# A change to a kernel

A Trainium2 kernel in raw Bass. Each change is traced through the code before it is run; then its result is given, and at the end why.

## The inputs

From the reference program:

~~~python
kernel_name = 'mk_seq_postln_d1_jaxref_r4_7e9052'
~~~

The reference program's inputs, by name, type and shape:

~~~text
L0_attn_x: float32 [8, 1024, 256]
L0_attn_Wq: float32 [256, 256]
L0_attn_bq: float32 [256]
L0_attn_Wk: float32 [256, 256]
L0_attn_bk: float32 [256]
L0_attn_Wv: float32 [256, 256]
L0_attn_bv: float32 [256]
L0_attn_Wo: float32 [256, 256]
L0_attn_bo: float32 [256]
L0_attn_gamma: float32 [256]
L0_attn_beta: float32 [256]
L0_ffn_w_gate: float32 [704, 256]
L0_ffn_w_up: float32 [704, 256]
L0_ffn_w_down: float32 [256, 704]
~~~

## The kernel

This version passes the check below. Parts that the changes do not touch are left out, as marked.

~~~python
from contextlib import ExitStack
import concourse.bass as bass
from concourse import mybir
F32 = mybir.dt.float32
F32R = mybir.dt.float32r
F16 = mybir.dt.float16
BF16 = mybir.dt.bfloat16
U16 = mybir.dt.uint16
U32 = mybir.dt.uint32
I32 = mybir.dt.int32
ALU = mybir.AluOpType
ACT = mybir.ActivationFunctionType
AX = mybir.AxisListType
P = 128
BLK = 16
HD = 16
EPS_K = 1e-6
EPS_LN = 1e-5
SCALE_MIN = 1e-12
NUDGE = 1.0 + 2.0 ** -21
F16_ONE = 2.0 ** -14
ROUND_HALF = 0x100
ROUND_MASK = 0xFE00
def after(eng, sem, count):
    if not (isinstance(count, int) and count <= 0):
        eng.wait_ge(sem, count)
def build(nc, x, Wq, bq, Wk, bk, Wv, bv, Wo, bo, gamma, beta, w_gate, w_up, w_down, out):
    B, S, D = x.shape
    I = w_gate.shape[0]
    KT = D // P
    TPB = S // P
    T = B * TPB
    HALF = TPB // 2
    LAG = 4
    STEPS = 6
    NP = TPB // 2
    IH = I // 2
    VW = D + I
    VB, VC = VW // BLK, 8
    DB, IB = D // BLK, I // BLK
    XC = D // P
    HC = VC - XC
    assert (D, TPB) == (256, 8) and I == 704
    x_rows = x.rearrange("b (p j) d -> (b p) (j d)", j=TPB)
    out_rows = out.rearrange("b (p j) d -> (b p) (j d)", j=TPB)
    with ExitStack() as ctx:
        def sb(name, shape, dt=F32):
            return ctx.enter_context(nc.sbuf_tensor(name, shape, dt))
        def sem(name):
            return ctx.enter_context(nc.semaphore(name))
# ... lines 51 to 67 left out
        ARENA = 16960
        arena = sb("arena", [P, ARENA])
        at = [0]
        def take(words):
            at[0] += words
            assert at[0] <= ARENA, at[0]
            return arena[:, at[0] - words:at[0]]
        xin = take(TPB * D).rearrange("p (j d) -> p j d", d=D)
        vb = take(3 * 2 * D).rearrange("p (r j c) -> p r j c", r=3, j=2)
        kexp = take(2 * D).rearrange("p (j c) -> p j c", j=2)
        krelu = take(2 * D).rearrange("p (j c) -> p j c", j=2)
        ksq = take(2 * D)
        kf = take(2 * 2 * D).rearrange("p (s n) -> p s n", s=2)
        khat = take(2 * 2 * D).rearrange("p (s j c) -> p s j c", s=2, j=2)
        kvt = take(KT * P).rearrange("p (m d) -> p m d", m=KT)
        qexp = take(2 * 512).rearrange("p (s n) -> p s n", s=2)
        qrelu = take(2 * 512).rearrange("p (s n) -> p s n", s=2)
        ssq, klog, kseed, ku, kv_ = (take(32) for _ in range(5))
        knorm = take(64).rearrange("p (s n) -> p s n", s=2)
        kept_from = at[0]
        qfT = take(KT * S).rearrange("p (m n) -> p m n", m=KT)
        mo = take(KT * D).rearrange("p (m d) -> p m d", m=KT)
        at_y1 = at[0]
        y1 = take(2 * 2 * D).rearrange("p (s j d) -> p s j d", s=2, j=2)
        z1 = take(2 * D).rearrange("p (j d) -> p j d", j=2)
        w1 = take(2 * 2 * D).rearrange("p (s j d) -> p s j d", s=2, j=2)
        xbeta = take(TPB * D).rearrange("p (j d) -> p j d", d=D)
        st1, st2 = (take(12).rearrange("p (j n) -> p j n", j=2) for _ in range(2))
        mv1, mv2 = (take(4).rearrange("p (j n) -> p j n", j=2) for _ in range(2))
        ve1, rstd1, nmr1, ve2 = (take(2) for _ in range(4))
        rstd2, nmr2 = (take(4).rearrange("p (s j) -> p s j", s=2) for _ in range(2))
        at[0] = 0
        am, sn, s14, inv = (take(2 * VB).rearrange("p (s n) -> p s n", s=2) for _ in range(4))
        vy = take(2 * VW).rearrange("p (s n) -> p s n", s=2)
        vq = take(VW).rearrange("p (s n) -> p s n", s=2)
        va = take(2 * VC * P).rearrange("p (s n) -> p s n", s=2)
        gact = take(2 * IH).rearrange("p (s n) -> p s n", s=2)
        h = take(2 * I).rearrange("p (s n) -> p s n", s=2)
        r3 = take(2 * D).rearrange("p (s d) -> p s d", s=2)
        ob = take(2 * 2 * D).rearrange("p (s j d) -> p s j d", s=2, j=2)
        st3 = take(12).rearrange("p (s n) -> p s n", s=2)
        mv3 = take(4).rearrange("p (s n) -> p s n", s=2)
        ve3, rstd3, nmean3, nmr3 = (take(2) for _ in range(4))
        assert at[0] <= kept_from
        scratch = resid[:, :, :, :].rearrange("p t g e -> p (t g e)")
        NW = 2 * I * D // P + D * I // P
        wraw, wy, wa = (scratch[:, i * NW:(i + 1) * NW] for i in range(3))
        wqn = scratch[:, 3 * NW:3 * NW + NW // 2].bitcast(F16)
        o = 3 * NW + NW // 2
        wkv_st = scratch[:, o:o + KT * 2 * D].rearrange("p (k n) -> p k n", k=KT)
# ... lines 118 to 121 left out
        wam, wsn, ws14, winv = wsmall
        rows_st = w1.rearrange("p s j d -> p (s j d)")[0:2, 0:3 * D + P]
        def halves(y):
            return y.bitcast(BF16).rearrange("p (n two) -> p n two", two=2)[:, :, 1]
        def blocks(a):
            return a.rearrange("p (g e) -> p g e", e=BLK)
        def each(a):
            return a.unsqueeze(2).broadcast_to([P, a.shape[1], BLK])
        xT_hi, xT_lo = (a[:, :].rearrange("p (k n) -> p k n", k=KT) for a in (actT_hi, actT_lo))
        vT_hi, vT_lo = (a[:, :].rearrange("p (s c n) -> p s c n", s=2, c=VC) for a in (actT_hi, actT_lo))
        def f32(a):
            return a.bitcast(F32)
        ps = [ctx.enter_context(nc.psum_tensor(f"bank{i}", [P, 512], F32)) for i in range(8)]
        consts_in, watt_in, wffn_in = sem("consts_in"), sem("watt_in"), sem("wffn_in")
        consts_set, small_set = sem("consts_set"), sem("small_set")
        watt_hi, watt_lo = sem("watt_hi"), sem("watt_lo")
        w_amax, w_nudged, w_scale_s, w_scaled, w_f16, w_half, w_rounded, w_deq, mask_s = (
            sem(n) for n in ("w_amax", "w_nudged", "w_scales", "w_scaled", "w_f16", "w_half", "w_rounded", "w_deq", "mask"))
        wT_ps, wT_hi, wT_lo = sem("wT_ps"), sem("wT_hi"), sem("wT_lo")
        x_in = [sem(f"x_in{i}") for i in range(2)]
        xT_ps, xT_hi_s, xT_lo_s = sem("xT_ps"), sem("xT_hi_done"), sem("xT_lo_done")
        rows_in, rows_st_s, rows_hi_s, rows_lo_s, rows_s = sem("rows_in"), sem("rows_whole"), sem("rows_hi"), sem("rows_lo"), sem("rows_done")
        kv_ps, v_s, k_act, k_feat, k_sq, k_ssq, k_log, k_seed, k_u, k_v, k_norm, k_hat, kv_acc = (
            sem(n) for n in ("kv_ps", "v_copied", "k_act", "k_feat", "k_sq", "k_ssq", "k_log", "k_seed", "k_u",
                             "k_v", "k_norm", "k_hat", "kv_acc"))
        kvt_s, mo_ps, mo_sb = sem("kvt_done"), sem("mo_ps"), sem("mo_sb")
        q_ps, q_act, q_feat = sem("q_ps"), sem("q_act"), sem("q_feat")
        x_plus = sem("x_plus")
        o_ps, y1_s, st1_s, mv1_s, ve1_s, rstd1_s, nmr1_s, z1_s, zg_s, w1_s = (
            sem(n) for n in ("o_ps", "y1_done", "st1_done", "mv1_done", "ve1_done", "rstd1_done", "nmr1_done", "z1_done",
                             "zg_done", "w1_done"))
        st2_s, mv2_s, ve2_s, rstd2_s, nmr2_s, x1_s = (
            sem(n) for n in ("st2_done", "mv2_done", "ve2_done", "rstd2_done", "nmr2_done", "x1_done"))
        phase_a = sem("phase_a")
        am_s, sn_s, scale_s, scaled, f16_s, half_s, round_s, deq_s, pad_s = (
            sem(n) for n in ("amax", "nudged", "scales", "scaled", "f16", "half", "rounded", "dequantised", "pad"))
        vT_ps, vT_hi_s, vT_lo_s = sem("vT_ps"), sem("vT_hi"), sem("vT_lo")
        gu_ps, g_act, h_s = sem("gu_ps"), sem("g_act"), sem("h_done")
        dn_ps, r3_s, st3_s, mv3_s, ve3_s, rstd3_s, nmean3_s, nmr3_s, ob_s = (
            sem(n) for n in ("dn_ps", "r3_done", "st3_done", "mv3_done", "ve3_done", "rstd3_done", "nmean3_done",
                             "nmr3_done", "ob_done"))
        stored = [sem(f"stored{i}") for i in range(2)]
        GU_TILES = 2 * I // P
        DW = KT * I
        CH = [(0, DW), (DW, DW + 6 * D), (DW + 6 * D, NW)]
        WG = []
# ... lines 168 to 175 left out
        W_BANKS = (2, 3, 6, 7)
        def wg_view(g):
            _, cols, hi, _ = WG[g]
            v = ps[W_BANKS[g % 4]][:, 0:len(cols) * P]
            return v if len(hi.shape) == 2 else v.rearrange("p (k n) -> p k n", n=P)
        def there(t):
            return not isinstance(t, int) or 0 <= t < T
        def joint(n):
            return there(n) or there(n - LAG)
        def columns(n):
            return 0 if there(n) else D, VW if there(n - LAG) else D
        def chunks(n):
            return 0 if there(n) else XC, VC if there(n - LAG) else XC
        def bank_chunks(n):
            c0, c1 = chunks(n)
            return [(ps[4 + a // 4][:, a % 4 * P:(a % 4 + b - a) * P].rearrange("p (k n) -> p k n", n=P), a, b)
                    for a, b in ((c0, min(c1, 4)), (4, c1)) if a < b]
        block = ctx.enter_context(nc.Block())
        @block.sync
        def _(sp):
            for hf in range(2):
                sp.dma_start(xin[:, hf * HALF:(hf + 1) * HALF, :],
                             x_rows[0:P, hf * HALF * D:(hf + 1) * HALF * D]).then_inc(x_in[hf], 16)
            sp.dma_start(wkv_st[:, :, 0:D], Wk.rearrange("(k p) n -> p k n", p=P)).then_inc(watt_in, 16)
            sp.dma_start(wkv_st[:, :, D:2 * D], Wv.rearrange("(k p) n -> p k n", p=P)).then_inc(watt_in, 16)
            sp.dma_start(wq_st, Wq.rearrange("(k p) n -> p k n", p=P)).then_inc(watt_in, 16)
            gu = wraw[:, DW:NW].rearrange("p (i d) -> p i d", d=D)
            whole, part = I // P, I % P
            sp.dma_start(gu[:, 0:whole, :], w_gate[0:whole * P, :].rearrange("(i p) d -> p i d", p=P)).then_inc(wffn_in, 16)
            sp.dma_start(gu[0:part, whole, :], w_gate[whole * P:I, :]).then_inc(wffn_in, 16)
            sp.dma_start(gu[part:P, whole, :], w_up[0:P - part, :]).then_inc(wffn_in, 16)
            sp.dma_start(gu[:, whole + 1:GU_TILES, :],
                         w_up[P - part:I, :].rearrange("(i p) d -> p i d", p=P)).then_inc(wffn_in, 16)
            sp.dma_start(wraw[:, 0:DW].rearrange("p (n c) -> p n c", n=KT),
                         w_down.rearrange("(n p) c -> p n c", p=P)).then_inc(wffn_in, 16)
            with sp.Fori(0, B - 1) as b:
                t0 = b * TPB
                for hf in range(2):
                    sp.wait_ge(xT_ps, t0 + (HALF * (hf + 1)))
                    sp.wait_ge(x_plus, t0 + (HALF * (hf + 1)))
                    sp.dma_start(xin[:, hf * HALF:(hf + 1) * HALF, :],
                                 x_rows[bass.ds(b * P + P, P), hf * HALF * D:(hf + 1) * HALF * D]
                                 ).then_inc(x_in[hf], 16)
            with sp.Fori(0, B) as b:
                t0 = b * TPB
                for r in range(NP):
                    sp.wait_ge(ob_s, t0 + (2 * r + 2))
                    sp.dma_start(out_rows[bass.ds(b * P, P), r * 2 * D:(r + 1) * 2 * D],
                                 ob[:, r % 2, :, :].rearrange("p j d -> p (j d)")).then_inc(stored[r % 2], 16)
            for i in range(2):
                sp.wait_ge(stored[i], 16 * T // 4)
        @block.tensor
        def _(pe):
            def split_product(dst, stat, mov, n, begun=False):
                for k in range(n):
                    (sh, sl), (mh, ml) = stat(k), mov(k)
                    nc.tensor.matmul(dst, sl, mh, start=(k == 0 and not begun), stop=False)
                    nc.tensor.matmul(dst, sh, ml, start=False, stop=False)
                    last = nc.tensor.matmul(dst, sh, mh, start=False, stop=(k == n - 1))
                return last
            def x_transpose(t0, r):
                for j in (2 * r, 2 * r + 1):
                    if j % HALF == 0:
                        pe.wait_ge(x_in[j // HALF], t0 * 2 + 16)
                    after(pe, xT_lo_s, t0 + (j - 1))
                    for k in range(KT):
                        last = nc.tensor.transpose(ps[j % 2][:, k * P:(k + 1) * P], xin[:, j, k * P:(k + 1) * P],
                                                   ident[:, :])
                    last.then_inc(xT_ps, 1)
            def kv_project(t0, r):
                for j in (2 * r, 2 * r + 1):
                    pe.wait_ge(xT_lo_s, t0 + (j + 1))
                    after(pe, k_act, t0 + 2 * r)
                    after(pe, v_s, t0 + 2 * r)
                    c = slice(j * P, (j + 1) * P)
                    nc.tensor.matmul(ps[2 + j % 2][:, :], rows[:, 3 * D:], rows[:, 0:2 * D], start=True, stop=False)
                    split_product(ps[2 + j % 2][:, :], lambda k: (xT_hi[:, k, c], xT_lo[:, k, c]),
                                  lambda k: (wkv_hi[:, k, :], wkv_lo[:, k, :]), KT, begun=True).then_inc(kv_ps, 1)
            def kv_accumulate(t0, r):
                pe.wait_ge(k_hat, t0 + (2 * r + 2))
                if r == 0:
                    after(pe, kvt_s, t0)
                for jj in range(2):
# ... lines 259 to 275 left out
            def kv_out(t0):
                for m in range(KT):
                    pe.wait_ge(kvt_s, t0 + (4 * (m + 1)))
                    pe.wait_ge(q_act, t0 + (6 + 2 * m))
                    nc.tensor.matmul(ps[6 + m][:, 0:D], kvt[:, m, :], wo_sb[:, m, :],
                                     start=True, stop=True).then_inc(mo_ps, 4)
            def attend(t0, r):
                for j in (2 * r, 2 * r + 1):
                    if j == 0:
                        pe.wait_ge(mo_sb, t0 + TPB)
                    if j % HALF == 0:
                        pe.wait_ge(q_feat, t0 + (HALF * (j // HALF + 1)))
                    if j >= 2:
                        pe.wait_ge(y1_s, t0 + (j - 1))
# ... lines 290 to 293 left out
                    last.then_inc(o_ps, 1)
            def batch(t0, new=True, old=True, more=True):
                for s in range(STEPS):
                    if new and s < NP:
                        kv_project(t0, s)
                    if new and s < 2:
                        x_transpose(t0, s + 2)
                    if old and s < NP:
                        attend(t0 - TPB, s)
                    if new and s >= NP:
                        q_project(t0, s - NP)
                    if new and s >= 2:
                        kv_accumulate(t0, s - 2)
                if more:
                    x_transpose(t0 + TPB, 0)
                if new:
                    kv_out(t0)
                if more:
                    x_transpose(t0 + TPB, 1)
# ... lines 313 to 316 left out
            pe.wait_ge(rows_s, 2)
            batch(0, old=False)
            pe.wait_ge(k_act, TPB)
            pe.wait_ge(v_s, TPB)
# ... lines 321 to 377 left out
        def _(act):
# ... lines 379 to 394 left out
            def w_f16_chunk(c):
                a, b = CH[c]
                act.wait_ge(w_scaled, c + 1)
                nc.scalar.activation(wqn[:, a:b], halves(wy[:, a:b]), ACT.Copy, scale=F16_ONE).then_inc(w_f16, 1)
            def x_high(t0, r):
                for j in (2 * r, 2 * r + 1):
                    act.wait_ge(xT_ps, t0 + (j + 1))
                    nc.scalar.activation(xT_hi[:, :, j * P:(j + 1) * P],
                                         ps[j % 2][:, 0:D].rearrange("p (k n) -> p k n", k=KT),
                                         ACT.Copy).then_inc(xT_hi_s, 1)
            def k_maps(t0, r, jj):
                act.wait_ge(kv_ps, t0 + (2 * r + jj + 1))
                nc.scalar.activation(kexp[:, jj, :], ps[2 + jj][:, 0:D], ACT.Exp)
                nc.scalar.activation(krelu[:, jj, :], ps[2 + jj][:, 0:D], ACT.Relu).then_inc(k_act, 1)
            def k_squares(t0, r):
                act.wait_ge(k_feat, t0 + (2 * r + 2))
                nc.scalar.activation(ksq, kf[:, r % 2, :], ACT.Square).then_inc(k_sq, 2)
            def k_seeds(t0, r):
                act.wait_ge(k_ssq, t0 + (2 * r + 2))
                nc.scalar.activation(klog, ssq, ACT.Ln, bias=eps_k[:, :]).then_inc(k_log, 2)
                act.wait_ge(k_log, t0 + (2 * r + 2))
                nc.scalar.activation(kseed, klog, ACT.Exp, scale=-0.5).then_inc(k_seed, 2)
            def q_maps(t0, u):
                act.wait_ge(q_ps, t0 + (2 * (u + 1)))
                after(act, q_feat, t0 + (2 * (u - 1)))
                b = bq_c[:, u % KT:u % KT + 1]
                nc.scalar.activation(qexp[:, u % 2, :], ps[6 + u % 2][:, :], ACT.Exp, bias=b)
                nc.scalar.activation(qrelu[:, u % 2, :], ps[6 + u % 2][:, :], ACT.Relu, bias=b).then_inc(q_act, 2)
            def ln1_apply(t0, r):
                act.wait_ge(nmr1_s, t0 + (2 * r + 2))
                for jj in range(2):
                    last = nc.scalar.activation(z1[:, jj, :], y1[:, r % 2, jj, :], ACT.Identity,
                                                scale=rstd1[:, jj:jj + 1], bias=nmr1[:, jj:jj + 1])
                last.then_inc(z1_s, 2)
            def ln2_apply(t0, r):
                act.wait_ge(nmr2_s, t0 + (2 * r + 2))
                for jj in range(2):
                    nc.scalar.activation(resid[:, bass.ds(t0 + (2 * r + jj), 1), :, :].rearrange("p t g e -> p (t g e)"),
                                         w1[:, r % 2, jj, :], ACT.Identity, scale=rstd2[:, r % 2, jj:jj + 1],
                                         bias=nmr2[:, r % 2, jj:jj + 1]).then_inc(x1_s, 1)
            def batch(t0, new=True, old=True, more=True, weights=False):
                u0 = t0 - TPB
                for s in range(STEPS):
                    if new and s < NP:
                        k_maps(t0, s, 0)
                    if new and s < NP:
                        k_maps(t0, s, 1)
                    if new and 0 <= s - 1 < NP:
                        k_seeds(t0, s - 1)
                    if new and s < 2:
                        x_high(t0, s + 2)
                    if new and s >= NP:
                        q_maps(t0, 2 * (s - NP))
                        q_maps(t0, 2 * (s - NP) + 1)
                    if more and s == STEPS - 1:
                        x_high(t0 + TPB, 0)
                    if old and 3 <= s < STEPS - 1:
                        ln2_apply(u0, s - 3)
                    if old and 0 <= s - 1 < NP:
                        ln1_apply(u0, s - 1)
                    if new and s < NP:
                        k_squares(t0, s)
                    if not new:
                        begin(s)
                    if weights and 0 <= s - 2 < len(CH):
                        w_f16_chunk(s - 2)
                if new:
                    for m in range(KT):
                        act.wait_ge(mo_ps, t0 + (4 * (m + 1)))
                        nc.scalar.activation(mo[:, m, :], ps[6 + m][:, 0:D], ACT.Copy).then_inc(mo_sb, 4)
                if more:
                    x_high(t0 + TPB, 1)
                if old:
                    ln2_apply(u0, 2)
                    ln2_apply(u0, 3)
            first_highs()
            batch(0, old=False, weights=True)
            for g, (_, _, hi, _) in enumerate(WG):
                act.wait_ge(wT_ps, g + 1)
                nc.scalar.activation(hi, wg_view(g), ACT.Copy).then_inc(wT_hi, 1)
# ... lines 475 to 479 left out
            def to_f16(n, s):
                a, b = columns(n)
                act.wait_ge(scaled, n + 1)
                after(act, deq_s, n - 1)
                nc.scalar.activation(vq[:, s, :].bitcast(F16)[:, a:b], halves(vy[:, s, a:b]), ACT.Copy,
                                     scale=F16_ONE).then_inc(f16_s, 1)
# ... lines 486 to 493 left out
            def silu(t, half):
                act.wait_ge(gu_ps, 2 * t + (half + 1))
                after(act, h_s, 2 * t + (half - 1))
                nc.scalar.activation(gact[:, half, :], ps[2 * half][:, 0:IH], ACT.Silu).then_inc(g_act, 1)
# ... lines 498 to 515 left out
            def begin(s):
                if s == 1:
                    act.wait_ge(phase_a, 4)
                    to_f16(0, 0)
                elif s == 2:
                    to_f16(1, 1)
                elif s == 3:
                    high(0, 0)
                    to_f16(2, 0)
# ... lines 525 to 533 left out
        def _(dve):
# ... lines 535 to 538 left out
            def first_lows():
                dve.wait_ge(rows_in, 4 * 16)
                dve.wait_ge(small_set, 4)
                nc.vector.tensor_tensor(rows_st[:, 2 * D:3 * D], rows_st[:, 2 * D:3 * D], beta_b[0:2, :],
                                        ALU.subtract).then_inc(rows_st_s, 1)
                x_low(0, 0)
                dve.wait_ge(rows_hi_s, 1)
                nc.vector.tensor_tensor(rows[:, 0:3 * D], rows_st[:, 0:3 * D], f32(rows_hi[:, 0:3 * D]),
                                        ALU.subtract).then_inc(rows_lo_s, 1)
                nc.vector.tensor_copy(rows[:, 3 * D:], f32(rows_hi[:, 3 * D:])).then_inc(rows_s, 1)
                dve.wait_ge(rows_lo_s, 1)
                nc.vector.tensor_copy(rows[0:1, 0:3 * D], f32(rows_hi[0:1, 0:3 * D])).then_inc(rows_s, 1)
                x_low(0, 1)
                for i, (lo, hi, st) in enumerate(((wkv_lo, wkv_hi, wkv_st), (wq_lo, wq_hi, wq_st))):
                    dve.wait_ge(watt_hi, i + 1)
                    nc.vector.tensor_tensor(lo[:, :, :], st, f32(hi[:, :, :]), ALU.subtract).then_inc(watt_lo, 1)
            def scales_of(a, sn_, s14_, inv_, sem_sn, sem_sc, v):
                nc.vector.tensor_scalar(sn_, a, NUDGE / 6.0, SCALE_MIN * NUDGE, ALU.mult, ALU.max).then_inc(sem_sn, 1)
                nc.vector.tensor_scalar(s14_, a, 1.0 / 6.0 / F16_ONE, SCALE_MIN / F16_ONE, ALU.mult, ALU.max)
                dve.wait_ge(sem_sn, v)
                nc.vector.reciprocal(inv_, sn_).then_inc(sem_sc, 1)
            def half_up(q, sem_half, sem_round, v):
                nc.vector.tensor_scalar(q, q, ROUND_HALF, None, ALU.add).then_inc(sem_half, 1)
                dve.wait_ge(sem_half, v)
                nc.vector.tensor_scalar(q, q, ROUND_MASK, None, ALU.bitwise_and).then_inc(sem_round, 1)
# ... lines 564 to 570 left out
            def w_round(c):
                dve.wait_ge(w_f16, c + 1)
                half_up(wqn[:, CH[c][0]:CH[c][1]].bitcast(U16), w_half, w_rounded, c + 1)
            def x_low(t0, r):
                for j in (2 * r, 2 * r + 1):
                    c = slice(j * P, (j + 1) * P)
                    dve.wait_ge(xT_hi_s, t0 + (j + 1))
                    nc.vector.tensor_tensor(xT_lo[:, :, c], ps[j % 2][:, 0:D].rearrange("p (k n) -> p k n", k=KT),
                                            f32(xT_hi[:, :, c]), ALU.subtract).then_inc(xT_lo_s, 1)
            def v_copy(t0, r, jj):
                if r == 3:
                    dve.wait_ge(kv_acc, t0 + 2)
                dve.wait_ge(k_act, t0 + (2 * r + jj + 1))
                nc.vector.tensor_copy(vb[:, r % 3, jj, :], ps[2 + jj][:, D:2 * D]).then_inc(v_s, 1)
            def k_features(t0, r):
                dve.wait_ge(k_act, t0 + (2 * r + 2))
                after(dve, k_hat, t0 + (2 * r - 2))
                nc.vector.scalar_tensor_tensor(out=kf[:, r % 2, :], in0=kexp.rearrange("p j c -> p (j c)"), scalar=1.0,
                                               in1=krelu.rearrange("p j c -> p (j c)"), op0=ALU.min,
                                               op1=ALU.add).then_inc(k_feat, 2)
            def k_sums(t0, r):
                dve.wait_ge(k_sq, t0 + (2 * r + 2))
                after(dve, k_norm, t0 + 2 * r)
                nc.vector.tensor_reduce(ssq, ksq.rearrange("p (g e) -> p g e", e=HD), AX.X, ALU.add).then_inc(k_ssq, 2)
            def k_newton(t0, r, part):
                v = t0 + (2 * r + 2)
                if part == 0:
                    dve.wait_ge(k_seed, v)
                    nc.vector.scalar_tensor_tensor(out=ku, in0=ssq, scalar=EPS_K, in1=kseed, op0=ALU.add,
                                                   op1=ALU.mult).then_inc(k_u, 2)
                elif part == 1:
                    dve.wait_ge(k_u, v)
                    nc.vector.scalar_tensor_tensor(out=kv_, in0=ku, scalar=-0.5, in1=kseed, op0=ALU.mult,
                                                   op1=ALU.mult).then_inc(k_v, 2)
                else:
                    dve.wait_ge(k_v, v)
                    nc.vector.scalar_tensor_tensor(out=knorm[:, r % 2, :], in0=kv_, scalar=1.5, in1=kseed, op0=ALU.add,
                                                   op1=ALU.mult).then_inc(k_norm, 2)
            def q_features(t0, u):
                dve.wait_ge(q_act, t0 + (2 * (u + 1)))
                nc.vector.scalar_tensor_tensor(out=qfT[:, u % KT, (u // KT) * 512:(u // KT + 1) * 512],
                                               in0=qexp[:, u % 2, :], scalar=1.0, in1=qrelu[:, u % 2, :],
                                               op0=ALU.min, op1=ALU.add).then_inc(q_feat, 2)
            def ln1_sum(t0, r):
                for jj in range(2):
                    j = 2 * r + jj
                    dve.wait_ge(o_ps, t0 + (j + 1))
                    if jj == 0:
                        dve.wait_ge(x_plus, t0 + (2 * r + 2))
                    nc.vector.tensor_tensor(y1[:, r % 2, jj, :], ps[6 + j % 2][:, 0:D], xbeta[:, j, :],
                                            ALU.add).then_inc(y1_s, 1)
            def ln_stats(t0, r, y, st, s_y, s_st):
                dve.wait_ge(s_y, t0 + (2 * r + 2))
                for jj in range(2):
                    nc.vector.bn_stats(st[:, jj, :], y[:, r % 2, jj, :]).then_inc(s_st, 1)
            def ln_means(t0, r, st, mv, s_st, s_mv):
                dve.wait_ge(s_st, t0 + (2 * r + 2))
                nc.vector.nop(nofuse=True)
                for jj in range(2):
                    nc.vector.bn_aggr(mv[:, jj, :], st[:, jj, :]).then_inc(s_mv, 1)
            def add_eps(t0, r, mv, eps, ve, s_mv, s_ve):
                dve.wait_ge(s_mv, t0 + (2 * r + 2))
                nc.vector.tensor_scalar(ve, mv[:, :, 1], eps, None, ALU.add).then_inc(s_ve, 2)
            def shift(t0, r, mv, rstd, nmr, s_rstd, s_nmr):
                dve.wait_ge(s_rstd, t0 + (2 * r + 2))
                nc.vector.scalar_tensor_tensor(out=nmr, in0=mv[:, :, 0], scalar=-1.0, in1=rstd, op0=ALU.mult,
                                               op1=ALU.mult).then_inc(s_nmr, 2)
            def ln2_shift(t0, r):
                shift(t0, r, mv2, rstd2[:, r % 2, :], nmr2[:, r % 2, :], rstd2_s, nmr2_s)
            def batch(t0, new=True, old=True, more=True, weights=False):
                u0 = t0 - TPB
                for s in range(STEPS):
                    ln1, ln2, newton = old and s < NP, old and 2 <= s < STEPS - 1, new and 0 <= s - 1 < NP
                    if newton:
                        k_sums(t0, s - 1)
                    if new and s < NP:
                        v_copy(t0, s, 0)
                        v_copy(t0, s, 1)
                    if old and 0 < s < NP:
                        shift(u0, s - 1, mv1, rstd1, nmr1, rstd1_s, nmr1_s)
                    if old and 3 <= s < STEPS - 1:
                        ln2_shift(u0, s - 3)
                    if new and s < NP:
                        k_features(t0, s)
                    if newton:
                        k_newton(t0, s - 1, 0)
                    if ln2:
                        ln_stats(u0, s - 2, w1, st2, w1_s, st2_s)
                    if new and s < 2:
                        x_low(t0, s + 2)
                    if ln1:
                        ln1_sum(u0, s)
                    if newton:
                        k_newton(t0, s - 1, 1)
                    if ln2:
                        ln_means(u0, s - 2, st2, mv2, st2_s, mv2_s)
                    if ln1:
                        ln_stats(u0, s, y1, st1, y1_s, st1_s)
                    if newton:
                        k_newton(t0, s - 1, 2)
                    if ln1:
                        ln_means(u0, s, st1, mv1, st1_s, mv1_s)
                    if ln2:
                        add_eps(u0, s - 2, mv2, EPS_LN, ve2, mv2_s, ve2_s)
                    if ln1:
                        add_eps(u0, s, mv1, EPS_K, ve1, mv1_s, ve1_s)
                    if old and s == NP:
                        shift(u0, s - 1, mv1, rstd1, nmr1, rstd1_s, nmr1_s)
                    if new and s >= NP:
                        q_features(t0, 2 * (s - NP))
                    if new and s == STEPS - 1:
                        dve.wait_ge(kv_acc, t0 + TPB)
                        for m in range(KT):
                            nc.vector.tensor_tensor(kvt[:, m, :], ps[4 + m][:, 0:P], headmask[:, :],
                                                    ALU.mult).then_inc(kvt_s, 4)
                    if new and s >= NP:
                        q_features(t0, 2 * (s - NP) + 1)
                    if not new:
                        begin(s)
                    if weights and s < len(CH):
                        w_scales(s)
                    if weights and 0 <= s - 3 < len(CH):
                        w_round(s - 3)
                if more:
                    x_low(t0 + TPB, 0)
                if old:
                    ln2_shift(u0, 2)
                    ln_stats(u0, 3, w1, st2, w1_s, st2_s)
                    ln_means(u0, 3, st2, mv2, st2_s, mv2_s)
                    add_eps(u0, 3, mv2, EPS_LN, ve2, mv2_s, ve2_s)
                if more:
                    x_low(t0 + TPB, 1)
                if old:
                    ln2_shift(u0, 3)
            first_lows()
            dve.wait_ge(consts_set, 4)
            batch(0, old=False, weights=True)
            for g, (_, _, hi, lo) in enumerate(WG):
                dve.wait_ge(wT_hi, g + 1)
                nc.vector.tensor_tensor(lo, wg_view(g), f32(hi), ALU.subtract).then_inc(wT_lo, 1)
            with dve.Fori(1, B - 1) as b:
                batch(b * TPB)
            batch(T - TPB, more=False)
            nc.vector.drain().then_inc(phase_a, 1)
            def x1(t):
                return resid[:, bass.ds(t, 1), :, :]
            def amax_x(n, s):
                after(dve, scale_s, n - 1)
                nc.vector.tensor_reduce(am[:, s, 0:DB], x1(n).rearrange("p t g e -> p (t g) e"), AX.X, ALU.max,
                                        apply_absolute_value=True).then_inc(am_s, 1 if there(n - LAG) else 2)
            def amax_h(n, s):
                after(dve, scale_s, n - 1)
                dve.wait_ge(h_s, 2 * n - (2 * LAG - 2))
                nc.vector.tensor_reduce(am[:, s, DB:VB], blocks(h[:, s, :]), AX.X, ALU.max,
                                        apply_absolute_value=True).then_inc(am_s, 1 if there(n) else 2)
            def joint_scales(n, s):
                a, b = (c // BLK for c in columns(n))
                dve.wait_ge(am_s, 2 * n + 2)
                after(dve, deq_s, n - 1)
                scales_of(am[:, s, a:b], sn[:, s, a:b], s14[:, s, a:b], inv[:, s, a:b], sn_s, scale_s, n + 1)
            def round_off(n, s):
                a, b = columns(n)
                dve.wait_ge(f16_s, n + 1)
                half_up(vq[:, s, :].bitcast(U16)[:, a:b], half_s, round_s, n + 1)
            def low(n, s):
                parts = bank_chunks(n)
                for i, (view, a, b) in enumerate(parts):
                    dve.wait_ge(vT_hi_s, 2 * n + 1 + i)
                    last = nc.vector.tensor_tensor(vT_lo[:, s, a:b, :], view, f32(vT_hi[:, s, a:b, :]), ALU.subtract)
                last.then_inc(vT_lo_s, 1)
# ... lines 741 to 746 left out
            def residual(t, s):
                dve.wait_ge(dn_ps, t + 1)
                after(dve, ob_s, t - 1)
                nc.vector.tensor_tensor(r3[:, s, :].unsqueeze(1), ps[6 + s][:, 0:D].unsqueeze(1),
                                        x1(t).rearrange("p t g e -> p t (g e)"), ALU.add).then_inc(r3_s, 1)
            def ln3_stats(t, s):
                dve.wait_ge(r3_s, t + 1)
                nc.vector.bn_stats(st3[:, s, :], r3[:, s, :]).then_inc(st3_s, 1)
            def ln3_mean(t, s):
                dve.wait_ge(st3_s, t + 1)
                nc.vector.nop(nofuse=True)
                nc.vector.bn_aggr(mv3[:, s, :], st3[:, s, :]).then_inc(mv3_s, 1)
            def ln3_var(t, s):
                dve.wait_ge(mv3_s, t + 1)
                nc.vector.tensor_scalar(ve3[:, s:s + 1], mv3[:, s, 1:2], EPS_LN, None, ALU.add).then_inc(ve3_s, 1)
            def step(t, n):
                s, o = n % 2, (n + 1) % 2
# ... lines 764 to 786 left out
            def begin(s):
                if s == 1:
                    dve.wait_ge(phase_a, 4)
                    nc.vector.memset(va[:, :, VW:VC * P], 0.0).then_inc(pad_s, 1)
                    dve.wait_ge(x1_s, 4)
                    amax_x(0, 0)
                    joint_scales(0, 0)
                elif s == 2:
                    amax_x(1, 1)
                    joint_scales(1, 1)
                    round_off(0, 0)
                elif s == 3:
                    amax_x(2, 0)
                    round_off(1, 1)
                    joint_scales(2, 0)
                    low(0, 0)
                elif s == 4:
                    amax_x(3, 1)
                    joint_scales(3, 1)
# ... lines 806 to 815 left out
        def _(pool):
            nc.gpsimd.memset(ident[:, :], 0.0).then_inc(consts_set, 1)
            pool.wait_ge(consts_set, 1)
            nc.gpsimd.affine_select(out=ident[:, :], in_=ident[:, :], compare_op=ALU.not_equal, fill=1.0, base=0,
                                    pattern=[[-1, P]], channel_multiplier=1).then_inc(consts_set, 1)
            pool.wait_ge(consts_set, 2)
            nc.gpsimd.memset(headmask[:, :], 1.0).then_inc(mask_s, 1)
            hm = headmask[:, :].rearrange("p (g e) -> p g e", e=HD)
            pool.wait_ge(mask_s, 1)
            nc.gpsimd.affine_select(out=hm, in_=hm, compare_op=ALU.is_ge, fill=0.0, base=0,
                                    pattern=[[-HD, P // HD], [0, HD]], channel_multiplier=1).then_inc(mask_s, 1)
            pool.wait_ge(mask_s, 2)
            nc.gpsimd.affine_select(out=hm, in_=hm, compare_op=ALU.is_ge, fill=0.0, base=HD - 1,
                                    pattern=[[HD, P // HD], [0, HD]], channel_multiplier=-1).then_inc(consts_set, 2)
            pool.wait_ge(small_set, 4)
            pool.wait_ge(consts_in, 3 * 16)
            pool.wait_ge(rows_in, 4 * 16)
            def w_scaled_chunk(c):
                a, b = CH[c]
                pool.wait_ge(w_scale_s, c + 1)
                nc.gpsimd.tensor_tensor(blocks(wy[:, a:b]), blocks(wraw[:, a:b]), each(winv[:, a // BLK:b // BLK]),
                                        ALU.mult).then_inc(w_scaled, 1)
            def w_deq_chunk(c):
                a, b = CH[c]
                pool.wait_ge(w_rounded, c + 1)
                nc.gpsimd.tensor_tensor(blocks(wa[:, a:b]), blocks(wqn[:, a:b]), each(ws14[:, a // BLK:b // BLK]),
                                        ALU.mult).then_inc(w_deq, 1)
            def x_bias(t0, r):
                if r % 2 == 0:
                    pool.wait_ge(x_in[r // 2], t0 * 2 + 16)
                after(pool, w1_s, t0 - TPB + (2 * r + 2))
                nc.gpsimd.tensor_tensor(xbeta[:, 2 * r:2 * r + 2, :], xin[:, 2 * r:2 * r + 2, :],
                                        beta_b[:, :].unsqueeze(1).broadcast_to([P, 2, D]),
                                        ALU.add).then_inc(x_plus, 2)
            def k_normalise(t0, r):
                pool.wait_ge(k_norm, t0 + (2 * r + 2))
                after(pool, kv_acc, t0 + (2 * r - 2))
                nc.gpsimd.tensor_tensor(khat[:, r % 2, :, :].rearrange("p j (g e) -> p (j g) e", e=HD),
                                        blocks(kf[:, r % 2, :]), each(knorm[:, r % 2, :]),
                                        ALU.mult).then_inc(k_hat, 2)
            def ln1_affine(t0, r):
                v = t0 + (2 * r + 2)
                pool.wait_ge(z1_s, v)
                nc.gpsimd.tensor_tensor(z1, z1, gamma_b[:, :].unsqueeze(1).broadcast_to([P, 2, D]),
                                        ALU.mult).then_inc(zg_s, 2)
                pool.wait_ge(zg_s, v)
                nc.gpsimd.tensor_tensor(w1[:, r % 2, :, :], z1, xbeta[:, 2 * r:2 * r + 2, :], ALU.add).then_inc(w1_s, 2)
            def root(t0, r, ve, rstd, s_ve, s_rstd):
                pool.wait_ge(s_ve, t0 + (2 * r + 2))
                nc.gpsimd.tensor_tensor(rstd, ve, mhalf[:, :].broadcast_to([P, 2]), ALU.pow).then_inc(s_rstd, 2)
            def batch(t0, new=True, old=True, more=True, weights=False):
                u0 = t0 - TPB
                for s in range(STEPS):
                    if new and s == NP:
                        k_normalise(t0, s - 1)
                    if old and s >= NP:
                        root(u0, s - 2, ve2, rstd2[:, s % 2, :], ve2_s, rstd2_s)
                    if old and 0 <= s - 1 < NP:
                        ln1_affine(u0, s - 1)
                    if new and 0 < s < NP:
                        k_normalise(t0, s - 1)
                    if old and 2 <= s < NP:
                        root(u0, s - 2, ve2, rstd2[:, s % 2, :], ve2_s, rstd2_s)
                    if old and s < NP:
                        root(u0, s, ve1, rstd1, ve1_s, rstd1_s)
                    if new and 0 <= s - 1 < NP:
                        x_bias(t0, s - 1)
                    if not new:
                        begin(s)
                    if weights and 0 <= s - 1 < len(CH):
                        w_scaled_chunk(s - 1)
                    if weights and 0 <= s - 3 < len(CH):
                        w_deq_chunk(s - 3)
            batch(0, old=False, weights=True)
            with pool.Fori(1, B - 1) as b:
                batch(b * TPB)
            batch(T - TPB, more=False)
            nc.gpsimd.drain().then_inc(phase_a, 1)
            def over_scales(n, s):
                pool.wait_ge(scale_s, n + 1)
                after(pool, f16_s, n - 1)
                if there(n - LAG):
                    last = nc.gpsimd.tensor_tensor(blocks(vy[:, s, D:VW]), blocks(h[:, s, :]), each(inv[:, s, DB:VB]),
                                                   ALU.mult)
                if there(n):
                    last = nc.gpsimd.tensor_tensor(blocks(vy[:, s, 0:D]),
                                                   resid[:, bass.ds(n, 1), :, :].rearrange("p t g e -> p (t g) e"),
                                                   each(inv[:, s, 0:DB]), ALU.mult)
                last.then_inc(scaled, 1)
            def dequantise(n, s):
                a, b = columns(n)
                pool.wait_ge(round_s, n + 1)
                after(pool, vT_ps, n - 1)
                nc.gpsimd.tensor_tensor(blocks(va[:, s, a:b]), blocks(vq[:, s, :].bitcast(F16)[:, a:b]),
                                        each(s14[:, s, a // BLK:b // BLK]), ALU.mult).then_inc(deq_s, 1)
            def ln3_root(t, s):
                pool.wait_ge(ve3_s, t + 1)
                nc.gpsimd.tensor_tensor(rstd3[:, s:s + 1], ve3[:, s:s + 1], mhalf[:, :], ALU.pow).then_inc(rstd3_s, 1)
                nc.gpsimd.tensor_tensor(nmean3[:, s:s + 1], mv3[:, s, 0:1], mone[:, :], ALU.mult).then_inc(nmean3_s, 1)
                pool.wait_ge(rstd3_s, t + 1)
                pool.wait_ge(nmean3_s, t + 1)
                nc.gpsimd.tensor_tensor(nmr3[:, s:s + 1], nmean3[:, s:s + 1], rstd3[:, s:s + 1],
                                        ALU.mult).then_inc(nmr3_s, 1)
            def step(t, n):
                if joint(t + 3):
                    over_scales(t + 3, (n + 1) % 2)
                if joint(t + 2):
                    dequantise(t + 2, n % 2)
                if there(t - 5):
                    ln3_root(t - 5, (n + 1) % 2)
            def begin(s):
                if s == 1:
                    pool.wait_ge(phase_a, 4)
                    over_scales(0, 0)
                elif s == 2:
                    over_scales(1, 1)
                    dequantise(0, 0)
                elif s == 3:
                    dequantise(1, 1)
                    over_scales(2, 0)
            batch(T, new=False, more=False)
            for t in range(12):
                step(t, t % 4)
            with pool.Fori(3, T // 4 - 1) as i:
                for n in range(4):
                    step(i * 4 + n, n)
            for t in range(T - 4, T + 6):
                step(t, t % 4)
_INS = ["L0_attn_x", "L0_attn_Wq", "L0_attn_bq", "L0_attn_Wk", "L0_attn_bk", "L0_attn_Wv", "L0_attn_bv", "L0_attn_Wo",
        "L0_attn_bo", "L0_attn_gamma", "L0_attn_beta", "L0_ffn_w_gate", "L0_ffn_w_up", "L0_ffn_w_down"]
def kernel(**inputs):
# ... lines 947 to 952 left out
    for name in _INS:
        a = _np.ascontiguousarray(inputs[name])
        arrays[f"in_{name}_dram"] = a
        args.append(nc.dram_tensor(f"in_{name}_dram", a.shape, _mybir.dt.from_np(a.dtype), kind="ExternalInput").ap())
    shape = inputs["L0_attn_x"].shape
    args.append(nc.dram_tensor("out_dram", shape, _mybir.dt.float32, kind="ExternalOutput").ap())
# ... lines 959 to 962 left out
~~~

## The check

Each version is built for the chip and then run in the instruction-level simulator with its race detector on. The run must end, and the outputs must be finite and agree with the reference within bounds. A version can fail by a data race, a semaphore race, a deadlock, NaN or inf, wrong values, a read of memory that it has not written, or a refusal by the build. The simulator fills memory that was never written with NaN and refuses most reads of bytes that still belong to an earlier tile.

## Change 1, to the kernel above

~~~diff
--- before.py
+++ after.py
@@ -93,7 +93,8 @@
         w1 = take(2 * 2 * D).rearrange("p (s j d) -> p s j d", s=2, j=2)
         xbeta = take(TPB * D).rearrange("p (j d) -> p j d", d=D)
         st1, st2 = (take(12).rearrange("p (j n) -> p j n", j=2) for _ in range(2))
-        mv1, mv2 = (take(4).rearrange("p (j n) -> p j n", j=2) for _ in range(2))
+        mv1 = take(4).rearrange("p (j n) -> p j n", j=2)
+        mv2 = take(8).rearrange("p (s j n) -> p s j n", s=2, j=2)
         ve1, rstd1, nmr1, ve2 = (take(2) for _ in range(4))
         rstd2, nmr2 = (take(4).rearrange("p (s j) -> p s j", s=2) for _ in range(2))
         at[0] = 0
@@ -138,7 +139,7 @@
         w_amax, w_nudged, w_scale_s, w_scaled, w_f16, w_half, w_rounded, w_deq, mask_s = (
             sem(n) for n in ("w_amax", "w_nudged", "w_scales", "w_scaled", "w_f16", "w_half", "w_rounded", "w_deq", "mask"))
         wT_ps, wT_hi, wT_lo = sem("wT_ps"), sem("wT_hi"), sem("wT_lo")
-        x_in = [sem(f"x_in{i}") for i in range(2)]
+        x_in = [sem(f"x_in{i}") for i in range(NP)]
         xT_ps, xT_hi_s, xT_lo_s = sem("xT_ps"), sem("xT_hi_done"), sem("xT_lo_done")
         rows_in, rows_st_s, rows_hi_s, rows_lo_s, rows_s = sem("rows_in"), sem("rows_whole"), sem("rows_hi"), sem("rows_lo"), sem("rows_done")
         kv_ps, v_s, k_act, k_feat, k_sq, k_ssq, k_log, k_seed, k_u, k_v, k_norm, k_hat, kv_acc = (
@@ -193,9 +194,8 @@
         block = ctx.enter_context(nc.Block())
         @block.sync
         def _(sp):
-            for hf in range(2):
-                sp.dma_start(xin[:, hf * HALF:(hf + 1) * HALF, :],
-                             x_rows[0:P, hf * HALF * D:(hf + 1) * HALF * D]).then_inc(x_in[hf], 16)
+            for r in range(NP):
+                sp.dma_start(xin[:, 2 * r:2 * r + 2, :], x_rows[0:P, 2 * r * D:(2 * r + 2) * D]).then_inc(x_in[r], 16)
             sp.dma_start(wkv_st[:, :, 0:D], Wk.rearrange("(k p) n -> p k n", p=P)).then_inc(watt_in, 16)
             sp.dma_start(wkv_st[:, :, D:2 * D], Wv.rearrange("(k p) n -> p k n", p=P)).then_inc(watt_in, 16)
             sp.dma_start(wq_st, Wq.rearrange("(k p) n -> p k n", p=P)).then_inc(watt_in, 16)
@@ -210,12 +210,11 @@
                          w_down.rearrange("(n p) c -> p n c", p=P)).then_inc(wffn_in, 16)
             with sp.Fori(0, B - 1) as b:
                 t0 = b * TPB
-                for hf in range(2):
-                    sp.wait_ge(xT_ps, t0 + (HALF * (hf + 1)))
-                    sp.wait_ge(x_plus, t0 + (HALF * (hf + 1)))
-                    sp.dma_start(xin[:, hf * HALF:(hf + 1) * HALF, :],
-                                 x_rows[bass.ds(b * P + P, P), hf * HALF * D:(hf + 1) * HALF * D]
-                                 ).then_inc(x_in[hf], 16)
+                for r in range(NP):
+                    sp.wait_ge(xT_ps, t0 + (2 * r + 2))
+                    sp.wait_ge(x_plus, t0 + (2 * r + 2))
+                    sp.dma_start(xin[:, 2 * r:2 * r + 2, :],
+                                 x_rows[bass.ds(b * P + P, P), 2 * r * D:(2 * r + 2) * D]).then_inc(x_in[r], 16)
             with sp.Fori(0, B) as b:
                 t0 = b * TPB
                 for r in range(NP):
@@ -235,8 +234,8 @@
                 return last
             def x_transpose(t0, r):
                 for j in (2 * r, 2 * r + 1):
-                    if j % HALF == 0:
-                        pe.wait_ge(x_in[j // HALF], t0 * 2 + 16)
+                    if j % 2 == 0:
+                        pe.wait_ge(x_in[r], t0 * 2 + 16)
                     after(pe, xT_lo_s, t0 + (j - 1))
                     for k in range(KT):
                         last = nc.tensor.transpose(ps[j % 2][:, k * P:(k + 1) * P], xin[:, j, k * P:(k + 1) * P],
@@ -450,8 +449,10 @@
                         x_high(t0 + TPB, 0)
                     if old and 3 <= s < STEPS - 1:
                         ln2_apply(u0, s - 3)
-                    if old and 0 <= s - 1 < NP:
+                    if old and 0 < s < NP:
                         ln1_apply(u0, s - 1)
+                    if old and s == STEPS - 1:
+                        ln1_apply(u0, NP - 1)
                     if new and s < NP:
                         k_squares(t0, s)
                     if not new:
@@ -636,7 +637,7 @@
                 nc.vector.scalar_tensor_tensor(out=nmr, in0=mv[:, :, 0], scalar=-1.0, in1=rstd, op0=ALU.mult,
                                                op1=ALU.mult).then_inc(s_nmr, 2)
             def ln2_shift(t0, r):
-                shift(t0, r, mv2, rstd2[:, r % 2, :], nmr2[:, r % 2, :], rstd2_s, nmr2_s)
+                shift(t0, r, mv2[:, r % 2, :, :], rstd2[:, r % 2, :], nmr2[:, r % 2, :], rstd2_s, nmr2_s)
             def batch(t0, new=True, old=True, more=True, weights=False):
                 u0 = t0 - TPB
                 for s in range(STEPS):
@@ -646,16 +647,16 @@
                     if new and s < NP:
                         v_copy(t0, s, 0)
                         v_copy(t0, s, 1)
-                    if old and 0 < s < NP:
-                        shift(u0, s - 1, mv1, rstd1, nmr1, rstd1_s, nmr1_s)
-                    if old and 3 <= s < STEPS - 1:
-                        ln2_shift(u0, s - 3)
                     if new and s < NP:
                         k_features(t0, s)
                     if newton:
                         k_newton(t0, s - 1, 0)
                     if ln2:
                         ln_stats(u0, s - 2, w1, st2, w1_s, st2_s)
+                    if old and 0 < s < NP:
+                        shift(u0, s - 1, mv1, rstd1, nmr1, rstd1_s, nmr1_s)
+                    if old and s == 3:
+                        ln2_shift(u0, 0)
                     if new and s < 2:
                         x_low(t0, s + 2)
                     if ln1:
@@ -663,7 +664,7 @@
                     if newton:
                         k_newton(t0, s - 1, 1)
                     if ln2:
-                        ln_means(u0, s - 2, st2, mv2, st2_s, mv2_s)
+                        ln_means(u0, s - 2, st2, mv2[:, s % 2, :, :], st2_s, mv2_s)
                     if ln1:
                         ln_stats(u0, s, y1, st1, y1_s, st1_s)
                     if newton:
@@ -671,18 +672,20 @@
                     if ln1:
                         ln_means(u0, s, st1, mv1, st1_s, mv1_s)
                     if ln2:
-                        add_eps(u0, s - 2, mv2, EPS_LN, ve2, mv2_s, ve2_s)
+                        add_eps(u0, s - 2, mv2[:, s % 2, :, :], EPS_LN, ve2, mv2_s, ve2_s)
                     if ln1:
                         add_eps(u0, s, mv1, EPS_K, ve1, mv1_s, ve1_s)
                     if old and s == NP:
                         shift(u0, s - 1, mv1, rstd1, nmr1, rstd1_s, nmr1_s)
-                    if new and s >= NP:
-                        q_features(t0, 2 * (s - NP))
                     if new and s == STEPS - 1:
                         dve.wait_ge(kv_acc, t0 + TPB)
                         for m in range(KT):
                             nc.vector.tensor_tensor(kvt[:, m, :], ps[4 + m][:, 0:P], headmask[:, :],
                                                     ALU.mult).then_inc(kvt_s, 4)
+                    if new and s >= NP:
+                        q_features(t0, 2 * (s - NP))
+                    if old and s == NP:
+                        ln2_shift(u0, 1)
                     if new and s >= NP:
                         q_features(t0, 2 * (s - NP) + 1)
                     if not new:
@@ -695,12 +698,12 @@
                     x_low(t0 + TPB, 0)
                 if old:
                     ln2_shift(u0, 2)
-                    ln_stats(u0, 3, w1, st2, w1_s, st2_s)
-                    ln_means(u0, 3, st2, mv2, st2_s, mv2_s)
-                    add_eps(u0, 3, mv2, EPS_LN, ve2, mv2_s, ve2_s)
                 if more:
                     x_low(t0 + TPB, 1)
                 if old:
+                    ln_stats(u0, 3, w1, st2, w1_s, st2_s)
+                    ln_means(u0, 3, st2, mv2[:, 1, :, :], st2_s, mv2_s)
+                    add_eps(u0, 3, mv2[:, 1, :, :], EPS_LN, ve2, mv2_s, ve2_s)
                     ln2_shift(u0, 3)
             first_lows()
             dve.wait_ge(consts_set, 4)
@@ -841,8 +844,7 @@
                 nc.gpsimd.tensor_tensor(blocks(wa[:, a:b]), blocks(wqn[:, a:b]), each(ws14[:, a // BLK:b // BLK]),
                                         ALU.mult).then_inc(w_deq, 1)
             def x_bias(t0, r):
-                if r % 2 == 0:
-                    pool.wait_ge(x_in[r // 2], t0 * 2 + 16)
+                pool.wait_ge(x_in[r], t0 * 2 + 16)
                 after(pool, w1_s, t0 - TPB + (2 * r + 2))
                 nc.gpsimd.tensor_tensor(xbeta[:, 2 * r:2 * r + 2, :], xin[:, 2 * r:2 * r + 2, :],
                                         beta_b[:, :].unsqueeze(1).broadcast_to([P, 2, D]),
@@ -866,20 +868,26 @@
             def batch(t0, new=True, old=True, more=True, weights=False):
                 u0 = t0 - TPB
                 for s in range(STEPS):
-                    if new and s == NP:
+                    if new and 3 <= s <= NP:
                         k_normalise(t0, s - 1)
-                    if old and s >= NP:
-                        root(u0, s - 2, ve2, rstd2[:, s % 2, :], ve2_s, rstd2_s)
-                    if old and 0 <= s - 1 < NP:
+                    if old and s == NP:
+                        root(u0, 2, ve2, rstd2[:, 0, :], ve2_s, rstd2_s)
+                    if old and 0 < s < NP:
                         ln1_affine(u0, s - 1)
-                    if new and 0 < s < NP:
+                    if old and s == STEPS - 1:
+                        ln1_affine(u0, NP - 1)
+                    if new and 0 < s < 3:
                         k_normalise(t0, s - 1)
                     if old and 2 <= s < NP:
                         root(u0, s - 2, ve2, rstd2[:, s % 2, :], ve2_s, rstd2_s)
                     if old and s < NP:
                         root(u0, s, ve1, rstd1, ve1_s, rstd1_s)
-                    if new and 0 <= s - 1 < NP:
+                    if new and s in (1, 2):
                         x_bias(t0, s - 1)
+                    if new and s >= NP:
+                        x_bias(t0, s - 2)
+                    if old and s == STEPS - 1:
+                        root(u0, 3, ve2, rstd2[:, 1, :], ve2_s, rstd2_s)
                     if not new:
                         begin(s)
                     if weights and 0 <= s - 1 < len(CH):
~~~

### Trace

1. The hunks, in order.
   - `mv2` grows from 4 to 8 words with a slot dimension; `ve2` stays `take(2)`.
   - `x_in` becomes NP = 4 semaphores.
   - The SP first loads and reloads of `xin` go from two halves to four pairs.
   - PE `x_transpose` waits on `x_in[r]`.
   - Act: `ln1_apply(3)` moves from step 4 to step 5.
   - DVE `ln2_shift` takes `mv2[:, r % 2]`.
   - DVE `batch`: `shift` and `ln2_shift(0)` move below `ln_stats`; `ln2_shift(1)` moves to late in step 4; `kvt` goes ahead of `q_features`; in the tail, `ln_stats(3)` moves below `x_low`.
   - Pool: `x_bias` waits on `x_in[r]`, with r = 0, 1 at steps 1, 2 and r = 2, 3 at steps 4, 5.
   - Pool: `k_normalise`, `ln1_affine` and the `ve2` roots are reordered.

2. Space, in words. xin 2048, vb 1536, kexp, krelu and ksq 1536, kf 1024, khat 1024, kvt 256, qexp and qrelu 2048, five 32s and knorm 224: 9696. Then qfT 2048, mo 512, y1 1024, z1 512, w1 1024, xbeta 2048: 16864. st1 and st2 24, mv1 4, mv2 8, four 2s 8, rstd2 and nmr2 8: 16916. That is below 16960, so the assertion holds. The sliced `mv2[:, 1, :, :]` is [P, 2, 2], the shape that `mv[:, :, 1]` needs.

3. `x_in` counts. Each semaphore gains 16 per batch, and the waits are `t0 * 2 + 16`: 16 at t0 = 0, 32 at t0 = 8, 16B in the last batch. A reload of pair r waits for `xT_ps` and `x_plus` at `t0 + 2r + 2`, so both readers have passed their wait on the previous increment. Only one DMA per semaphore is in flight. The Trainium skill's DMA page asks for the full 16 on a dedicated semaphore, which is what this gives.

4. Can the later `x_bias` calls deadlock the reload? Pool raises `x_plus` to t0+2, +4 at steps 1, 2, and to t0+6, +8 at steps 4, 5. PE needs next-batch pairs 0 and 1 only at its batch end, and pairs 2 and 3 in steps 0 and 1 of the next batch. `x_bias(t0, 3)` needs `w1_s` at u0+8, raised by `ln1_affine(u0, 3)` just ahead of it in step 5. `xbeta` is therefore overwritten only after its last reader. No cycle appears.

5. Does Pool's `root(u0, 3, ve2, ...)` at step 5 hang? It needs `ve2_s` = u0+8 from the DVE tail. The DVE tail needs `x_low` of next pairs 0 and 1, `rstd2` of r = 2 (Pool step 4) and `w1_s` = u0+8 (Pool step 5, ahead of this root). Act issues `ln1_apply(3)` at step 5, after `nmr1_s` = u0+8 from DVE step 4. The chain ends, so the suspicion closes.

6. DVE waits of the moved `ln_stats`. Step 3 `ln_stats(1)` needs `w1_s` = u0+4: Pool step 2, Act step 2, DVE `shift(1)` in step 2. That `shift` now follows `ln_stats(0)`, which itself needs only step 1's `shift(0)`. Step 4 works likewise. `kvt` ahead of `q_features` at step 5: its `kv_acc` wait depends on `k_hat` from Pool step 4; the Act waits at step 5 on `q_feat` are t0+2 and t0+4, both from step 4. The bodies of `q_project` and `kv_accumulate` are partly unseen, so nothing more is claimed there.

7. `mv2` slots. `ln_means(r)` at step s = r+2 writes slot s % 2 = r % 2. At step 4 it writes slot 0 while `ln2_shift(1)`, now later, still needs slot 1. Slot 0's earlier reader, `ln2_shift(0)`, was in step 3 on the same engine; the `mv2_s` wait of step 3's `add_eps(1)` separates them. The second slot covers this move.

8. Does `ve2`, still one slot, survive the same move? DVE writes it in `nc.vector.tensor_scalar(ve, mv[:, :, 1], eps, ...)`; Pool reads it in `root`. Values with u0 as base:
   - Step 2: `add_eps(0)` writes, `ve2_s` = 2; Pool step 2 `root(0)` reads.
   - Step 3: `ln2_shift(0)` waits `rstd2_s` >= 2, then `add_eps(1)` writes. The wait orders this after `root(0)`.
   - Step 4: formerly `ln2_shift(1)`, which waits `rstd2_s` >= 4, stood ahead of `add_eps(2)`. Now `if old and s == NP: ln2_shift(u0, 1)` stands after it.
   - Tail: `ln2_shift(2)` waits `rstd2_s` >= 6 ahead of `add_eps(3)`. Ordered.

9. Is `add_eps(2)` ordered after `root(1)` by another path? Pool's step 3 order is `k_normalise(2)`, `ln1_affine(2)`, `root(1, ve2)`, `root(3, ve1)`. `add_eps(2)` waits `mv2_s`, hence `st2_s`, hence `w1_s` >= 6, which `ln1_affine(2)` raises *before* `root(1)` is issued. `root(1)` is not a predecessor of that increment. The next Pool signals are `rstd2_s` = 4, `rstd1_s` = 8 and step 4's `k_hat`.

10. Does DVE take any of those before `add_eps(2)`? At step 4 it runs `k_sums(3)` (waits `k_sq`, `k_norm`), `ln_stats(2)`, `k_newton(3, ...)` (waits `k_seed`, `k_u`, `k_v`) and `ln_means(2)`. `shift(u0, 3)`, which waits `rstd1_s` = 8, is issued after `add_eps(2)`. `k_sq` comes from Act step 3 and `k_seed` from Act's first work in step 4; neither follows a wait on Pool work after `root(1)`. The last `k_hat` that DVE took was t0+4, in step 3's `k_features(3)`, from Pool step 2. No path exists. Pool may still be reading `ve2` in `root(1)` when DVE overwrites it.

11. The other slot reuse. `rstd2[:, 0]` rewritten by `root(2)`: its reader `ln2_apply(0)` sits in Act step 3 ahead of `ln1_apply(2)`, whose `z1_s` leads through `w1_s` and `ve2_s` to `root(2)`. Slot 1 is covered through `ln1_apply(3)`, after `ln2_apply(1)`. These close.

12. Weighing. Space, counts, `mv2` and the reload hold up. The `ve2` write in `add_eps(2)` at step 4 against the read in Pool's `root(1)` at step 3 has lost the `rstd2_s` wait that ordered it, in every batch with `old`. Mixed values would show only on unlucky timing, whereas the unordered pair is there on any schedule, so the forecast is a report of a data race on `ve2`.

Verdict before the run: it fails with a data race (chance of passing: 5 in 100).

### Result

The version failed with a data race.

~~~text
RaceCondition: Single-core race (core 0)
WRITE(arena) without proper synchronization with prior op READ(arena) which is Pool instruction #40, but this WRITE is only synchronized with Pool instructions through #39.
Prior Instruction I-4591 :  PL TensorTensor out=[dt.float32@arena_set+16910:[[16960, 128], [1, 2]]] in=[dt.float32@arena_set+16906:[[16960, 128], [1, 2]], dt.float32@mhalf_set:[[1, 128], [0, 2]]] op=AluOpType.pow  update:S[rstd2_done]+=2
Current Instruction I-3278 : DVE TensorScalarPtr out=[dt.float32@arena_set+16906:[[16960, 128], [1, 2]]] in=[dt.float32@arena_set+16893:[[16960, 128], [2, 2]], 0.00001] op0=AluOpType.add reverse0=False op1=AluOpType.bypass reverse1=False apply_transpose=False is_tensor_scalar_addr=False is_scalar_tensor_tensor=False is_tensor_tensor_scan=False negate_second_output=False  update:S[ve2_done]+=2
~~~

## Trying a fix

Steps 8 to 10 found it. The DVE write to word 16906 is `ve2`; its input at 16893 is `mv2` slot 0, so r is even, and by steps 8 to 10 it is `add_eps(2)`. Pool instruction #40 reads 16906 and writes 16910, `rstd2` slot 1: `root(1)`. DVE is synchronised only through #39. A second `ve2` slot keeps the moved `ln2_shift(u0, 1)`.

~~~diff
--- before.py
+++ after.py
@@ -96,6 +96,6 @@
         mv1 = take(4).rearrange("p (j n) -> p j n", j=2)
         mv2 = take(8).rearrange("p (s j n) -> p s j n", s=2, j=2)
-        ve1, rstd1, nmr1, ve2 = (take(2) for _ in range(4))
-        rstd2, nmr2 = (take(4).rearrange("p (s j) -> p s j", s=2) for _ in range(2))
+        ve1, rstd1, nmr1 = (take(2) for _ in range(3))
+        ve2, rstd2, nmr2 = (take(4).rearrange("p (s j) -> p s j", s=2) for _ in range(3))
         at[0] = 0
         am, sn, s14, inv = (take(2 * VB).rearrange("p (s n) -> p s n", s=2) for _ in range(4))
@@ -673,5 +673,5 @@
                         ln_means(u0, s, st1, mv1, st1_s, mv1_s)
                     if ln2:
-                        add_eps(u0, s - 2, mv2[:, s % 2, :, :], EPS_LN, ve2, mv2_s, ve2_s)
+                        add_eps(u0, s - 2, mv2[:, s % 2, :, :], EPS_LN, ve2[:, s % 2, :], mv2_s, ve2_s)
                     if ln1:
                         add_eps(u0, s, mv1, EPS_K, ve1, mv1_s, ve1_s)
@@ -704,5 +704,5 @@
                     ln_stats(u0, 3, w1, st2, w1_s, st2_s)
                     ln_means(u0, 3, st2, mv2[:, 1, :, :], st2_s, mv2_s)
-                    add_eps(u0, 3, mv2[:, 1, :, :], EPS_LN, ve2, mv2_s, ve2_s)
+                    add_eps(u0, 3, mv2[:, 1, :, :], EPS_LN, ve2[:, 1, :], mv2_s, ve2_s)
                     ln2_shift(u0, 3)
             first_lows()
@@ -872,5 +872,5 @@
                         k_normalise(t0, s - 1)
                     if old and s == NP:
-                        root(u0, 2, ve2, rstd2[:, 0, :], ve2_s, rstd2_s)
+                        root(u0, 2, ve2[:, 0, :], rstd2[:, 0, :], ve2_s, rstd2_s)
                     if old and 0 < s < NP:
                         ln1_affine(u0, s - 1)
@@ -880,5 +880,5 @@
                         k_normalise(t0, s - 1)
                     if old and 2 <= s < NP:
-                        root(u0, s - 2, ve2, rstd2[:, s % 2, :], ve2_s, rstd2_s)
+                        root(u0, s - 2, ve2[:, s % 2, :], rstd2[:, s % 2, :], ve2_s, rstd2_s)
                     if old and s < NP:
                         root(u0, s, ve1, rstd1, ve1_s, rstd1_s)
@@ -888,5 +888,5 @@
                         x_bias(t0, s - 2)
                     if old and s == STEPS - 1:
-                        root(u0, 3, ve2, rstd2[:, 1, :], ve2_s, rstd2_s)
+                        root(u0, 3, ve2[:, 1, :], rstd2[:, 1, :], ve2_s, rstd2_s)
                     if not new:
                         begin(s)
~~~

`add_eps(2)` now reuses slot 0 after `ln2_shift(0)` has waited for `root(0)`, and `add_eps(3)` reuses slot 1 after `ln2_shift(1)`. In the next batch, the tail's `ln2_shift(2)` and `ln2_shift(3)` cover both slots. Space rises by 2 words, from 16916 to 16918, below 16960. No wait or count changes. The remaining risk is a second fault in the other reordered work, some of it meeting left-out lines; the printed orders close, so passing is likely. Chance of passing: 89 in 100.

The patched version passed the check.

The pass confirms that a second `ve2` slot removes the reported race; the patched version was not run on a chip. The patch cures the fault: no wait is added and the late `ln2_shift(u0, 1)` stays, at a cost of two arena words. Its hunks were tested only together. Putting `ln2_shift(u0, 1)` back ahead of `add_eps(2)` would be another place to mend, but would give up that move.

## Why change 1 failed

Rewriting a one-slot buffer whose last reader is on another engine needs a wait, or a chain of waits, that puts the write after that read; the rule is from the message and the code. In the passing kernel the early `ln2_shift` of step 4 supplied that wait as a side effect of its own need for `rstd2`. A chip could be harmed (not run): the Trainium skill's architecture page says engines are ordered only by semaphores and calls unsynchronised access a real hazard.

The trace in hindsight. Steps 8 to 10 decided it and hold: step 8 found the wait that had moved, step 9 the increment that comes too early to replace it, and step 10 that DVE takes no other wait that fills the gap.

Step 7's "`ln_means(r)` at step s = r+2" describes the loop alone, which covers r = 0, 1, 2; `ln_means(3)` runs in the tail, with slot 1 passed explicitly. The conclusion on `mv2` stands for it too.

The space total of 16916 recounts correctly. The patched version keeps the new loads, the deferred `x_bias` and the moved `kvt`, so those closures hold in the simulator. Step 6 left `q_project` and `kv_accumulate` open as partly unseen; the pass showed no fault there.

To carry over. When an instruction carrying a wait is moved later on its queue, check every buffer whose reuse that wait protected: here `mv2` was given a second slot for the move, while `ve2` depended on the same wait and kept one.
